# A change to a kernel

A Trainium2 kernel in raw Bass. Each change is traced through the code before it is run; then its result is given, and at the end why.

## The inputs

From the reference program:

~~~python
kernel_name = 'mk_decoder_postln_d1_seqx_r8_c9b5de'
~~~

The reference program's inputs, by name, type and shape:

~~~text
x: float32 [2, 512, 128]
ctx_1024: float32 [2, 32, 128]
L0_attn_Wq: float32 [128, 128]
L0_attn_bq: float32 [128]
L0_attn_Wk: float32 [128, 128]
L0_attn_bk: float32 [128]
L0_attn_Wv: float32 [128, 128]
L0_attn_bv: float32 [128]
L0_attn_Wo: float32 [128, 128]
L0_attn_bo: float32 [128]
L0_attn_rel_key: float32 [256, 8]
L0_xattn_ln_g: float32 [128]
L0_xattn_ln_b: float32 [128]
L0_xattn_Wq: float32 [128, 1024]
L0_xattn_Wkv: float32 [128, 2048]
L0_xattn_Wm: float32 [128, 1024]
L0_xattn_Wo: float32 [1024, 128]
L0_xattn_bo: float32 [128]
L0_ffn_wg: float32 [128, 8]
L0_ffn_W: float32 [8, 128, 128]
L0_ffn_b: float32 [8, 128]
~~~

## The kernel

This version passes the check below. Parts that the changes do not touch are left out, as marked.

~~~python
from contextlib import ExitStack
import concourse.bass as bass
from concourse import mybir
from concourse.alu_op_type import AluOpType as ALU
F32 = mybir.dt.float32
F32R = mybir.dt.float32r
BF16 = mybir.dt.bfloat16
ACT = mybir.ActivationFunctionType
AX = mybir.AxisListType
P = 128
NB, S, E = 2, 512, 128
T = S // P
EPS = 1e-5
NEG = -1e30
H, HD, REL = 16, 8, 256
QI = P // H
GI = 32
GT = GI // QI
G = S // GI
WIN = S - QI
TW = WIN + GI
SCALE_A = HD ** -0.5
def chunks(g):
    return -(-GI * (g + 1) // P)
TR0 = [sum(chunks(k) for k in range(g)) for g in range(G + 1)]
NTR = TR0[G]
assert NTR % 4 == 0
XD, M = 64, 32
NP = 8
KEYS = S + M
KH = KEYS // 2
NU = NP * T
SCALE_B = XD ** -0.5
NE, CAP = 8, NB * S // 8
EXPERT_BANKS = (0, 2, 6)
TT = NB * T
PREP_1 = (1, 3, 5, 7)
SETUP = (9, 11, 13)
WO_0, LN_0, APPLY_0, LN_1, APPLY_1, XN_0 = 17, 18, 20, 21, 23, 24
PIECES_0 = (25, 26, 27, 28)
LNS = ((0, "attention"), (0, "inner"), (1, "attention"), (1, "inner"), (0, "memories"), (1, "memories"))
LN_MORE = 2 * T + 1
LN_BEGIN, LN = 2 * T + 1, 3 * T + 1
N_LOADS_A, N_LOADS_B = 5, 9
OWN = (slice(0, XD), slice(XD, 2 * XD))
OTHER = OWN[::-1]
TOKENS = (slice(0, S), slice(M, KEYS))
MEMORIES = (slice(S, KEYS), slice(0, M))
MEM, Q, K, V = range(4)
A_PJ, V_PJ, G_PJ = 7, 10, 2
A_Q, A_K = 3, 6
V_MEM = 6
def decoder_layer(nc, x, ctx, wq, bq, wk, bk, wv, bv, wo, bo, rel, ln_g, ln_b, xwq, xwkv, xwm, xwo, xbo,
                  wg, we, be, out):
    with ExitStack() as stack:
        def sb(name, shape, dt=F32):
            return stack.enter_context(nc.sbuf_tensor(name, shape, dt))
        def sem(name):
            return stack.enter_context(nc.semaphore(name))
        ident = sb("ident", [P, P])
        ones_row = sb("ones_row", [1, P])
        ones_bf = sb("ones_bf", [P, P], BF16)
        before = sb("before", [P, P], BF16)
        head_mask = sb("head_mask", [P, H])
        quad_mask = sb("quad_mask", [P, 4])
        power = sb("power", [P, TT])
        rank = sb("rank", [P, NE])
        wqkv = sb("wqkv", [P, 3, E])
        wo_sb = sb("wo_sb", [P, E])
        bcols = sb("bcols", [P, 5])
        rows = sb("rows", [1, 3, E])
        rel_sb = sb("rel_sb", [P, REL // P, HD])
        rel_ext = sb("rel_ext", [HD, TW + QI])
        toep = sb("toep", [P, TW])
        xwo_sb = sb("xwo_sb", [P, NP, E])
        ctx_sb = sb("ctx_sb", [NB * M, E])
        ctxT = sb("ctxT", [P, NB * M])
        wg_sb = sb("wg_sb", [P, NE])
        we_sb = sb("we_sb", [P, NE, E])
        weT = sb("weT", [P, NE, E])
        be_sb = sb("be_sb", [NE, E])
        x_sb = [sb(f"x_sb{b}", [P, T, E]) for b in range(NB)]
        xT = sb("xT", [P, S])
        qT = [sb(f"qT{b}", [P, S]) for b in range(NB)]
        kT = [sb(f"kT{b}", [P, S]) for b in range(NB)]
        v_sb = [sb(f"v_sb{b}", [P, T, E]) for b in range(NB)]
        q_rep = sb("q_rep", [NB * QI * HD, H, S])
        q_heads = [sb(f"q_heads{k}", [P, GI, H]) for k in range(2)]
        q_pos = [sb(f"q_pos{k}", [P, GI, H]) for k in range(2)]
        prob_a = [sb(f"prob_a{k}", [P, GT, S]) for k in range(2)]
# ... lines 91 to 101 left out
        x2 = sb("x2", [P, TT, E])
# ... lines 103 to 115 left out
        x2T = sb("x2T", [P, TT * P])
        lg = sb("lg", [P, TT, NE])
        ex = sb("ex", [P, TT, NE])
        cand = sb("cand", [P, TT, NE])
        chosen = sb("chosen", [P, TT, NE])
        chosen_bf = sb("chosen_bf", [P, TT, NE], BF16)
        coef = sb("coef", [P, TT, NE])
        tok = sb("tok", [P, 5, TT])
        coefT = sb("coefT", [NE, TT * P])
        parts = [probT_a[:, k, :].rearrange("p (e n) -> p e n", n=E) for k in range(3)]
        y_out = sb("y_out", [P, TT, E])
        q_scratch = nc.dram_tensor("q_scratch", (NB, P, S), F32, kind="Internal").ap()
        bank = stack.enter_context(nc.psum_tensor("bank", [P, 8, 512], F32))
        ld_x, ld_q, ld_rel, ld_a, ld_b = [sem("ld_x0"), sem("ld_x1")], sem("ld_q"), sem("ld_rel"), sem("ld_a"), sem("ld_b")
        ld_pair = [sem("ld_pair0"), sem("ld_pair1")]
        sc_w, sc_r = sem("scratch_written"), sem("q_rep_loaded")
        g_const, v_set, pe_set, a_set = sem("g_const"), sem("v_set"), sem("pe_set"), sem("a_set")
        ld_toep = sem("toeplitz_loaded")
        pe_prep, v_prep, a_prep = sem("pe_prep"), sem("v_prep"), sem("a_prep")
        g_build = sem("g_build")
        pe_sa, v_maxa, a_expa, v_rca, v_na = sem("pe_scores_a"), sem("v_max_a"), sem("a_exp_a"), sem("v_recip_a"), sem("v_norm_a")
        pe_tra, v_eva, a_eva, pe_pva, v_oa = sem("pe_transposed_a"), sem("v_evac_a"), sem("a_evac_a"), sem("pe_pv_a"), sem("v_out_a")
        pe_wo, v_za, v_zb, v_ln, g_pow = sem("pe_wo"), sem("v_resid_a"), sem("v_resid_b"), sem("v_ln"), sem("g_pow")
        pe_xn, a_xn = sem("pe_xn"), sem("a_xn")
        pe_pj, a_pj, v_pj, g_pj = sem("pe_proj"), sem("a_proj"), sem("v_proj"), sem("g_proj")
        pe_sb, v_maxb, a_expb, v_rcb, v_nb, g_nb = sem("pe_scores_b"), sem("v_max_b"), sem("a_exp_b"), sem("v_recip_b"), sem("v_norm_b"), sem("g_norm_b")
        pe_trb, v_evb, v_evm, a_evb, pe_pvb, a_ob = sem("pe_transposed_b"), sem("v_evac_b"), sem("v_evac_mem"), sem("a_evac_b"), sem("pe_pv_b"), sem("a_out_b")
        pe_wob = sem("pe_wo_b")
        pe_m, v_m, a_m = sem("pe_moe"), sem("v_moe"), sem("a_moe")
# ... lines 145 to 150 left out
        def stand_alone(eng, name):
            eng.sem_inc(passed[name])
        block = stack.enter_context(nc.Block())
        @block.sync
        def _(sp):
            sp.dma_start(x_sb[0][:], x_rows[0]).then_inc(ld_x[0], 16)
            sp.dma_start(wqkv[:, 0, :], wq).then_inc(ld_q, 16)
            sp.dma_start(bcols[:, 0:1], bq.rearrange("(p a) -> p a", a=1)).then_inc(ld_q, 16)
            sp.dma_start(wqkv[:, 1, :], wk).then_inc(ld_a, 16)
            sp.dma_start(wqkv[:, 2, :], wv).then_inc(ld_a, 16)
            sp.dma_start(bcols[:, 1:2], bk.rearrange("(p a) -> p a", a=1)).then_inc(ld_a, 16)
            sp.dma_start(rows[:, 0, :], bv.rearrange("(a n) -> a n", a=1)).then_inc(ld_a, 16)
            sp.dma_start(rows[:, 1, :], bo.rearrange("(a n) -> a n", a=1)).then_inc(ld_a, 16)
            for b in range(NB):
                sp.wait_ge(a_prep, b + 1)
                sp.dma_start(q_scratch[b], qT[b][:]).then_inc(sc_w, 16)
                sp.wait_ge(sc_w, 16 * (b + 1))
                for i in range(b * QI, (b + 1) * QI):
                    sp.dma_start(q_rep[HD * i:HD * (i + 1), :, :],
                                 q_scratch[b].rearrange("(h d) i -> d h i", d=HD)).then_inc(sc_r, 16)
                if b == 0:
                    sp.dma_start(x_sb[1][:], x_rows[1]).then_inc(ld_x[1], 16)
                    sp.dma_start(wo_sb[:], wo).then_inc(ld_b, 16)
                    sp.dma_start(xwo_sb[:], xwo.rearrange("(c p) n -> p c n", p=P)).then_inc(ld_b, 16)
                    sp.dma_start(rows[:, 2, :], xbo.rearrange("(a n) -> a n", a=1)).then_inc(ld_b, 16)
                    sp.dma_start(bcols[:, 2:3], ln_g.rearrange("(p a) -> p a", a=1)).then_inc(ld_b, 16)
                    sp.dma_start(bcols[:, 3:4], ln_b.rearrange("(p a) -> p a", a=1)).then_inc(ld_b, 16)
                    sp.dma_start(ctx_sb[:], ctx.rearrange("b m e -> (b m) e")).then_inc(ld_b, 16)
                    sp.dma_start(wg_sb[:], wg).then_inc(ld_b, 16)
                    sp.dma_start(we_sb[:], we.rearrange("e f h -> f e h")).then_inc(ld_b, 16)
                    sp.dma_start(be_sb[:], be).then_inc(ld_b, 16)
            def load_pair(p, k):
                for j, src in enumerate((xwq[:, bass.ds(p * P, P)], xwkv[:, bass.ds(p * P, P)],
                                         xwkv[:, bass.ds(p * P + NP * P, P)], xwm[:, bass.ds(p * P, P)])):
                    sp.dma_start(w_pair[k][:, j, :], src).then_inc(ld_pair[k], 16)
            load_pair(0, 0)
            load_pair(1, 1)
            for b in range(NB):
                with sp.Fori(1 - b, NP // 2) as r:
                    for k in range(2):
                        sp.wait_ge(pe_pj, r * 8 + (b * 4 * NP + 4 * (k - 1)))
                        load_pair(r * 2 + k, k)
            for n in range(NB):
                sp.wait_ge(v_lnm, LN_MORE * (n + 1))
                sp.dma_start(out_rows[:, T * n:T * (n + 1), :], y_out[:, T * n:T * (n + 1), :]).then_inc(st_out, 16)
            sp.wait_ge(st_out, 16 * NB)
        @block.gpsimd
        def _(pool):
            def masked(out, base, mult, pattern, op, fill, n):
                pool.wait_ge(g_const, n)
                pool.affine_select(out=out, in_=out, compare_op=op, fill=fill, base=base, pattern=pattern,
                                   channel_multiplier=mult).then_inc(g_const, 1)
            pool.memset(ident[:], 0.0).then_inc(g_const, 1)
            masked(ident[:], 0, 1, [[-1, P]], ALU.not_equal, 1.0, 1)
            pool.memset(head_mask[:], 1.0).then_inc(g_const, 1)
            masked(head_mask[:], 0, 1, [[-HD, H]], ALU.is_ge, 0.0, 3)
            masked(head_mask[:], HD - 1, -1, [[HD, H]], ALU.is_ge, 0.0, 4)
            pool.memset(toep[:], 0.0).then_inc(g_const, 1)
            masked(toep[:], WIN - QI * HD, 1, [[-1, TW]], ALU.is_ge, NEG, 6)
            for k in range(2):
                pool.memset(q_pos[k][:], 0.0).then_inc(g_const, 1)
            pool.memset(ones_row[:], 1.0).then_inc(g_const, 1)
            for k in range(2):
                masked(q_pos[k][:].rearrange("p (t i) h -> p t i h", i=QI), -QI * HD, 1,
                       [[0, GT], [-1, QI], [0, H]], ALU.not_equal, 1.0, 9)
            pool.memset(power[:], -0.5).then_inc(g_const, 1)
            pool.memset(ones_bf[:], 1.0).then_inc(g_const, 1)
            pool.memset(before[:], 1.0).then_inc(g_const, 1)
            masked(before[:], -1, -1, [[1, P]], ALU.is_ge, 0.0, 15)
            pool.iota(rank[:], [[-1, NE]], base=NE, channel_multiplier=0, allow_small_or_imprecise_dtypes=True).then_inc(g_const, 1)
            def build(gg):
                k, b, g = gg % 2, gg // G, gg % G
                if g == 0:
                    pool.wait_ge(a_prep, b + 1)
                if gg >= 2:
                    pool.wait_ge(pe_sa, GT * (gg - 1))
                cols = qT[b][:, GI * g:GI * (g + 1)].unsqueeze(2).broadcast_to([P, GI, H])
                pool.tensor_tensor(q_heads[k][:], cols, head_mask[:].unsqueeze(1).broadcast_to([P, GI, H]),
                                   ALU.mult).then_inc(g_build, 1)
                if g == 0:
                    pool.wait_ge(sc_r, 16 * QI * (b + 1))
                if b > 0:
                    pool.wait_ge(g_build, 2 * gg + 1)
                n = QI * HD
                part = slice(n * b, n * (b + 1))
                rep = q_rep[part, :, GI * g:GI * (g + 1)].rearrange("p h (t i) -> p t i h", i=QI)
                pick = head_mask[part, QI * b:QI * (b + 1)].unsqueeze(1).unsqueeze(3).broadcast_to([n, GT, QI, H])
                pool.tensor_tensor(q_pos[k][0:n].rearrange("p (t i) h -> p t i h", i=QI), rep, pick,
                                   ALU.mult).then_inc(g_build, 1)
                if b > 0:
                    pool.wait_ge(g_build, 2 * gg + 2)
            def rsqrt(n):
                pool.wait_ge(v_ln, LN * n + LN_BEGIN)
                pool.tensor_tensor(rstd[:, 0:T], var_eps[:, 0:T], power[:, 0:T], ALU.pow).then_inc(g_pow, 1)
                pool.wait_ge(g_pow, n + 1)
            def normalise(u, i):
                pool.wait_ge(v_rcb, u * 2 + 1)
                stand_alone(pool, "pool")
                row = prob_b[i][:, 0, :]
                pool.tensor_scalar(row, row, stat_b[:, 2, 0:1], 1.0, ALU.mult,
                                   ALU.mult).then_inc(g_nb, 1)
# ... lines 252 to 257 left out
            def split_q(pg, k):
                pool.wait_ge(a_pj, pg * A_PJ + A_Q)
                for h in range(2):
                    if h == 1:
                        pool.wait_ge(g_pj, pg * G_PJ + 1)
                    stand_alone(pool, "pool")
                    pool.tensor_tensor(q_low[k][OWN[h], h, :], q_raw[OWN[h], :], q_high[k][OWN[h], h, :].bitcast(F32),
                                       ALU.subtract).then_inc(g_pj, 1)
                pool.wait_ge(g_pj, pg * G_PJ + 2)
            def unit(pg, k, it, slot=None):
                u = pg * 4 + it
                if slot != NB * NU - 1:
                    normalise(u + 1, 1 - it % 2)
                if it == 1 and (slot is None or slot < NB * NU - T):
                    pool.wait_ge(g_nb, u + 2)
                    split_q(pg + 1, 1 - k)
                if slot in (0, 1):
                    rsqrt(2 + slot)
                if slot == NU:
                    rsqrt(4)
# ... lines 278 to 289 left out
            for t in range(TT):
                part = parts[t % 3]
                pool.wait_ge(a_part, 4 * (t + 1))
                pool.tensor_tensor(part[:, 0:2, :], part[:, 0:2, :], part[:, 2:4, :], ALU.add).then_inc(g_sum, 1)
                pool.wait_ge(g_sum, 2 * t + 1)
                pool.tensor_tensor(part[:, 0, :], part[:, 0, :], part[:, 1, :], ALU.add).then_inc(g_sum, 1)
                if t == 5 or t == TT - 1:
                    b = int(t == TT - 1)
                    pool.wait_ge(v_lnm, LN_MORE * b + T + 1)
                    pool.tensor_tensor(rstd[:, T * b:T * (b + 1)], var_eps[:, T * b:T * (b + 1)],
                                       power[:, 0:T], ALU.pow).then_inc(g_powf, 1)
        @block.scalar
        def _(act):
            def copy(out, in_, done):
                act.activation(out, in_, ACT.Copy).then_inc(done, 1)
            act.dma_start(rel_sb[:], rel.rearrange("(c p) d -> p c d", p=P)).then_inc(ld_rel, 16)
            act.wait_ge(pe_set, 1)
            r_cols = bank[0:HD, 0, 0:REL]
            copy(rel_ext[:, REL:2 * REL], r_cols, a_set)
            act.activation(rel_ext[:, 0:REL], r_cols[:, 0:1].broadcast_to([HD, REL]), ACT.Copy).then_inc(a_set, 1)
            rest = TW + QI - 2 * REL
            act.activation(rel_ext[:, 2 * REL:], r_cols[:, REL - 1:REL].broadcast_to([HD, rest]), ACT.Copy).then_inc(a_set, 1)
            def prep_q(b, n):
                act.wait_ge(pe_prep, 4 * b + 2)
                act.activation(qT[b][:], bank[:, n, :], ACT.Identity, bias=bcols[:, 4:5],
                               scale=SCALE_A).then_inc(a_prep, 1)
            def xn_evac(b):
                act.wait_ge(pe_xn, b + 1)
                act.activation(xnT[b][:], bank[:, 7, :], ACT.Identity, bias=bcols[:, 3:4],
                               scale=bcols[:, 2:3]).then_inc(a_xn, 1)
            def exp_a(gg, t):
                act.wait_ge(v_maxa, GT * gg + t + 1)
                n = GI * (gg % G + 1)
                act.activation(prob_a[gg % 2][:, t, 0:n], bank[:, t, 0:n], ACT.Exp,
                               bias=stat_a[:, 0, gg % 2, t:t + 1], scale=1.0,
                               accum_out=stat_a[:, 1, gg % 2, t:t + 1]).then_inc(a_expa, 1)
            def piece(pg, k, j):
                act.wait_ge(pe_pj, pg * 4 + (j + 1))
                if j == Q:
                    act.activation(q_raw[:], bank[:, 7, :], ACT.Copy, scale=SCALE_B).then_inc(a_pj, 1)
                    for h in range(2):
                        act.activation(q_high[k][OWN[h], h, :], bank[OWN[h], 7, :], ACT.Copy,
                                       scale=SCALE_B).then_inc(a_pj, 1)
                if j == K:
                    copy(k_raw[:], bank[:, 7, :], a_pj)
                    for h in range(2):
                        copy(k_split[k][OWN[h], h, TOKENS[h]], bank[OWN[h], 7, :], a_pj)
                if j == V:
                    copy(v_pair[k][:], bank[:, 7, :].rearrange("p (t n) -> p t n", n=P), a_pj)
            def exp_b(u, h, i):
                act.wait_ge(v_maxb, u * 2 + (h + 1))
                act.activation(prob_b[i][:, h, :].rearrange("p (c n) -> p c n", c=2), bank[:, 2 * h:2 * h + 2, 0:KH],
                               ACT.Exp, bias=stat_b[:, 0, h:h + 1], scale=1.0,
                               accum_out=stat_b[:, 1, h:h + 1]).then_inc(a_expb, 1)
            act.wait_ge(v_set, 1)
            prep_q(0, 4)
            act.wait_ge(a_set, 3)
            act.wait_ge(g_const, 7)
            for i in range(QI):
                act.dma_start(toep[HD * i:HD * (i + 1), :],
                             rel_ext[:, QI - 1 - i:QI - 1 - i + TW]).then_inc(ld_toep, 16)
            for t in range(GT):
                exp_a(0, t)
            for gg in range(NB * G):
                if gg == PREP_1[1]:
                    prep_q(1, 7)
                if gg in SETUP:
                    n = SETUP.index(gg)
                    act.wait_ge(pe_set, n + 2)
                    if n < 2:
                        copy(weT[:, 4 * n:4 * n + 4, :], bank[:, 7, :].rearrange("p (e f) -> p e f", f=E), a_set)
                    else:
                        copy(ctxT[:], bank[:, 7, 0:NB * M], a_set)
                if gg == XN_0:
                    act.wait_ge(ld_b, 16 * N_LOADS_B)
                    xn_evac(0)
                if gg in PIECES_0[Q:]:
# ... lines 367 to 369 left out
                for t in range(GT):
# ... lines 371 to 375 left out
                    if t < chunks(gg % G) and n % 2 == 1:
                        rows_n = min(P, GI * (gg % G + 1) - P * t)
                        act.wait_ge(pe_tra, n + 1)
                        copy(probT_a[0:rows_n, t, :], bank[0:rows_n, 5, :], a_eva)
            def unit(pg, k, it, slot=None):
                u = pg * 4 + it
                last = slot == NB * NU - 1
                act.wait_ge(pe_trb, u * 2 + 2)
                copy(probT_b[1][:], bank[:, 5, :].rearrange("p (c n) -> p c n", n=P), a_evb)
                if not last:
                    exp_b(u + 1, 0, 1 - it % 2)
                    exp_b(u + 1, 1, 1 - it % 2)
                act.wait_ge(pe_pvb, u + 1)
                p = slot // T % NP if slot is not None else pg - pg_row[0]
                copy(outT_b[:, bass.ds(p, 1), it * P:(it + 1) * P], bank[:, 6, 0:P].unsqueeze(1), a_ob)
                if it != 2 and (slot is None or slot < NB * NU - T):
                    piece(pg + 1, 1 - k, (Q, K, None, V)[it])
                if slot == 3:
                    xn_evac(1)
# ... lines 395 to 398 left out
                    unit(b * NP, 0, it, b * NU + it)
                with act.Fori(0, NP // 2 - 1) as r:
                    for k in (1, 0):
                        for it in range(T):
                            unit(r * 2 + (b * NP + 2 - k), k, it)
                for it in range(T):
                    unit(b * NP + NP - 1, 1, it, b * NU + NU - T + it)
            for b in range(NB):
                act.wait_ge(pe_m, 2 * b + 1)
                copy(x2T[:, b * S:(b + 1) * S], bank[:, b, :], a_m)
            act.wait_ge(v_m, 2)
            act.activation(ex[:], lg[:], ACT.Exp).then_inc(a_m, 1)
            act.wait_ge(v_m, 10)
            def scaled_parts(t):
                act.wait_ge(pe_y, t + 1)
                if t >= 3:
                    act.wait_ge(v_fin, 2 * (t - 3) + 1)
                for e in range(4):
                    act.activation(parts[t % 3][:, e, :], bank[:, EXPERT_BANKS[t % 3] + 1, e * E:(e + 1) * E], ACT.Copy,
                                   scale=coef[:, t, 4 + e:5 + e]).then_inc(a_part, 1)
            scaled_parts(0)
            act.wait_ge(pe_m, 6)
            for b in range(NB):
                copy(coefT[:, b * S:(b + 1) * S], bank[0:NE, 4 + b, :], a_m)
# ... lines 423 to 425 left out
        def _(pe):
            def transpose_to(out, in_, k=P):
                return pe.transpose(out, in_, ident[0:k, 0:k])
            def add_bias(n, row):
                return pe.matmul(bank[:, n, :], ones_row[:], rows[:, row, :].unsqueeze(1).broadcast_to([1, T, E]),
                                 start=False, stop=True, skip_group_check=True)
            pe.wait_ge(ld_rel, 16)
            pe.wait_ge(g_const, 2)
            for c in range(REL // P):
                last = transpose_to(bank[0:HD, 0, c * P:(c + 1) * P], rel_sb[:, c, :])
            last.then_inc(pe_set, 1)
            def setup(n):
                if n == 0:
                    pe.wait_ge(ld_b, 16 * N_LOADS_B)
                    pe.wait_ge(v_prep, 6)
                else:
                    pe.wait_ge(a_set, n + 3)
                if n < 2:
                    for e in range(4):
                        last = transpose_to(bank[:, 7, e * E:(e + 1) * E], we_sb[:, 4 * n + e, :])
                else:
                    last = transpose_to(bank[:, 7, 0:NB * M], ctx_sb[:], NB * M)
                last.then_inc(pe_set, 1)
            def prep_x(b):
                pe.wait_ge(ld_x[b], 16)
                for t in range(T):
                    last = transpose_to(bank[:, 7, t * P:(t + 1) * P], x_sb[b][:, t, :])
                last.then_inc(pe_prep, 1)
            def prep(b, j, n):
                if j < 2:
                    pe.matmul(bank[:, n, :], wqkv[:, j, :], xT[:], start=True, stop=True).then_inc(pe_prep, 1)
                else:
                    for t in range(T):
                        pe.matmul(bank[:, n, t * E:(t + 1) * E], xT[:, t * P:(t + 1) * P], wqkv[:, 2, :],
                                  start=(t == 0), stop=False, skip_group_check=True)
                    add_bias(n, 0).then_inc(pe_prep, 1)
            def scores_a(gg, t):
                b, g = gg // G, gg % G
                if t == 0:
                    pe.wait_ge(g_build, 2 * (gg + 1))
                if g == 0 and t == 0:
                    pe.wait_ge(v_prep, b * 3 + 2)
                if gg == 0 and t == 0:
                    pe.wait_ge(ld_toep, 16 * QI)
                if gg > 0:
                    pe.wait_ge(a_expa, GT * (gg - 1) + t + 1)
                n = GI * (g + 1)
                first = WIN - (GI * g + QI * t)
                tile = slice(QI * t, QI * (t + 1))
                pe.matmul(bank[:, t, 0:n], q_heads[gg % 2][:, tile, :], kT[b][:, 0:n], start=True, stop=False)
                pe.matmul(bank[:, t, 0:n], q_pos[gg % 2][:, tile, :], toep[:, first:first + n],
                          start=False, stop=True).then_inc(pe_sa, 1)
            def evacuated(n):
                pe.wait_ge((v_eva, a_eva)[n % 2], n // 2 + 1)
            def transposes_a(gg, c):
                g = gg % G
                n = gg // G * NTR + TR0[g] + c
                if c == 0:
                    pe.wait_ge(v_na, GT * (gg + 1))
                if gg == 0 and c == 0:
                    pe.wait_ge(a_prep, 1)
                    pe.wait_ge(v_prep, 3)
                if n >= 2:
                    evacuated(n - 2)
# ... lines 490 to 494 left out
            def pv_a(gg, c):
# ... lines 496 to 499 left out
                if gg == G and c == 0:
                    pe.wait_ge(v_prep, 6)
                rows_n = min(P, GI * (g + 1) - P * c)
                for q in range(4):
# ... lines 504 to 509 left out
            def wo_a(b):
                pe.wait_ge(v_oa, 2 * G * (b + 1))
                for t in range(T):
                    pe.matmul(bank[:, 7, t * E:(t + 1) * E], outT_a[b][:, t * P:(t + 1) * P], wo_sb[:],
                              start=(t == 0), stop=False, skip_group_check=True)
                add_bias(7, 1).then_inc(pe_wo, 1)
            def xn_transposes(b):
                pe.wait_ge(v_ln, LN * (2 * b + 2))
                for t in range(T):
                    last = transpose_to(bank[:, 7, t * P:(t + 1) * P], x1n[:, t, :])
                last.then_inc(pe_xn, 1)
            def piece(pg, k, row, j, n=7, tiles=range(T)):
                first = isinstance(pg, int) and pg == 0
                if j == MEM:
# ... lines 524 to 526 left out
                    pe.matmul(bank[0:M, n, 3 * P:4 * P], memories, w_pair[k][:, 3, :], start=True,
                              stop=True).then_inc(pe_pj, 1)
                if j == Q:
                    if not first:
                        pe.wait_ge(a_pj, pg * A_PJ)
                    pe.matmul(bank[:, n, :], w_pair[k][:, 0, :], xnT[row][:], start=True, stop=True).then_inc(pe_pj, 1)
                if j == K:
                    pe.wait_ge(a_pj, pg * A_PJ + A_Q)
                    pe.matmul(bank[:, n, :], w_pair[k][:, 1, :], xnT[row][:], start=True, stop=True).then_inc(pe_pj, 1)
                if j == V:
                    if tiles[0] == 0:
# ... lines 538 to 541 left out
                    if tiles[-1] == T - 1:
                        last.then_inc(pe_pj, 1)
            def scores_b(pg, k, it, h, u=None):
                if h == 0 and u is not None:
                    pe.wait_ge(a_expb, u * 2 + 1)
                if it == 0 and h == 0:
                    pe.wait_ge(v_pj, pg * V_PJ + V_PJ)
                    pe.wait_ge(g_pj, pg * G_PJ + G_PJ)
                for c in range(2):
                    for q in (q_high, q_low):
                        last = pe.matmul(bank[:, 2 * h + c, 0:KH], q[k][:, h, it * P:(it + 1) * P],
                                         k_split[k][:, h, c * KH:(c + 1) * KH], start=(q is q_high), stop=(q is q_low))
                last.then_inc(pe_sb, 1)
            prep_x(0)
            pe.wait_ge(v_prep, 1)
            pe.wait_ge(ld_q, 2 * 16)
            prep(0, 0, 4)
            pe.wait_ge(ld_a, 16 * N_LOADS_A)
            prep(0, 1, 5)
            pe.wait_ge(g_const, 10)
            prep(0, 2, 6)
            pe.wait_ge(a_set, 3)
            for t in range(GT):
                scores_a(0, t)
            for gg in range(NB * G):
                if gg == PREP_1[0]:
                    prep_x(1)
                if gg == PREP_1[1]:
                    pe.wait_ge(v_prep, 4)
                    prep(1, 0, 7)
                if gg == PREP_1[2]:
                    pe.wait_ge(a_prep, 2)
                    prep(1, 1, 7)
                if gg == PREP_1[3]:
                    pe.wait_ge(v_prep, 5)
                    prep(1, 2, 7)
                if gg in SETUP:
                    setup(SETUP.index(gg))
                if gg == WO_0:
                    pe.wait_ge(a_set, 6)
                    wo_a(0)
                if gg == XN_0:
                    xn_transposes(0)
                if gg in PIECES_0:
                    if gg == PIECES_0[0]:
                        pe.wait_ge(a_xn, 1)
                    if gg == PIECES_0[Q]:
                        pe.wait_ge(v_pj, V_MEM)
                    piece(0, 0, 0, PIECES_0.index(gg))
# ... lines 591 to 594 left out
                if gg == NB * G - 1:
                    pe.wait_ge(v_set, 8)
                    pe.wait_ge(a_expa, NB * G * GT)
                for t in range(GT):
# ... lines 599 to 607 left out
            def wo_b(pairs, tiles):
                for p in pairs:
                    for t in tiles:
                        pe.matmul(bank[:, 7, t * E:(t + 1) * E], outT_b[:, p, t * P:(t + 1) * P],
                                  xwo_sb[:, p, :], start=(p == 0 and t == 0), stop=False, skip_group_check=True)
            def unit(pg, k, row, it, slot=None):
                u = pg * 4 + it
                def next_scores(h):
                    if it < T - 1:
                        scores_b(pg, k, it + 1, h, u)
                    elif slot != NB * NU - 1:
                        scores_b(pg + 1, 1 - k, 0, h, u)
# ... lines 620 to 677 left out
                with pe.Fori(0, NP // 2 - 1) as r:
                    for k in (1, 0):
                        for it in range(T):
                            unit(r * 2 + (b * NP + 2 - k), k, b, it)
                for it in range(T):
                    unit(b * NP + NP - 1, 1, b, it, b * NU + NU - T + it)
            pe.wait_ge(a_ob, NB * NU)
            wo_b((NP - 1, ), range(T))
            add_bias(7, 2).then_inc(pe_wob, 1)
            for b in range(NB):
                pe.wait_ge(v_ln, (len(LNS) - 1 + b) * LN)
                for t in range(T):
                    last = transpose_to(bank[:, b, t * P:(t + 1) * P], x2[:, b * T + t, :])
                last.then_inc(pe_m, 1)
                pe.wait_ge(a_m, b + 1)
                for t in range(b * T, (b + 1) * T):
                    last = pe.matmul(bank[:, 4, t * NE:(t + 1) * NE], x2T[:, t * P:(t + 1) * P], wg_sb[:],
                                     start=True, stop=True)
                last.then_inc(pe_m, 1)
            def experts(t):
                if t >= 3:
                    pe.wait_ge(v_acc, 4 * (t - 2))
                    pe.wait_ge(a_part, 4 * (t - 2))
                for c in range(2):
                    last = pe.matmul(bank[:, EXPERT_BANKS[t % 3] + c, :], x2T[:, t * P:(t + 1) * P],
                                     weT[:, 4 * c:4 * c + 4, :].rearrange("p e f -> p (e f)"), start=True, stop=True)
                last.then_inc(pe_y, 1)
            experts(0)
            pe.wait_ge(v_m, 8)
            pe.wait_ge(g_const, 17)
            for t in range(TT - 1):
                pe.matmul(bank[:, 5, (t + 1) * NE:TT * NE], ones_bf[:],
                          chosen_bf[:, t:t + 1, :].broadcast_to([P, TT - 1 - t, NE]),
                          start=(t == 0), stop=False, skip_group_check=True)
            pe.matmul(bank[:, 5, 0:TT * NE], before[:], chosen_bf[:].rearrange("p t e -> p (t e)"),
                      start=False, stop=True, skip_group_check=True).then_inc(pe_m, 1)
            experts(1)
            pe.wait_ge(v_zb, NB)
            experts(2)
            pe.wait_ge(v_m, 10)
            for t in range(TT):
                last = transpose_to(bank[0:NE, 4 + t // 4, (t % 4) * P:(t % 4 + 1) * P], coef[:, t, :])
            last.then_inc(pe_m, 1)
            pe.wait_ge(a_m, 5)
            for t in range(TT):
                last = pe.matmul(bank[:, 4 + t // 4, (t % 4) * P:(t % 4 + 1) * P], coefT[:, t * P:(t + 1) * P],
                                 be_sb[:], start=True, stop=True)
            last.then_inc(pe_m, 1)
            for t in range(3, TT):
                experts(t)
        @block.vector
        def _(dve):
            dve.wait_ge(ld_q, 2 * 16)
            dve.tensor_scalar(bcols[:, 4:5], bcols[:, 0:1], SCALE_A, None, ALU.mult).then_inc(v_set, 1)
            dve.wait_ge(g_const, 5)
            dve.tensor_reduce(quad_mask[:], head_mask[:].rearrange("p (c q) -> p q c", q=4), AX.X,
                              ALU.add).then_inc(v_set, 1)
            def prep_x(b):
                dve.wait_ge(pe_prep, b * 4 + 1)
                dve.tensor_copy(xT[:], bank[:, 7, :]).then_inc(v_prep, 1)
            def prep_k(b, n):
                dve.wait_ge(pe_prep, b * 4 + 3)
                dve.tensor_scalar(kT[b][:], bank[:, n, :], bcols[:, 1:2], None, ALU.add).then_inc(v_prep, 1)
            def prep_v(b, n):
                dve.wait_ge(pe_prep, b * 4 + 4)
                dve.tensor_copy(v_sb[b][:], bank[:, n, :].rearrange("p (t e) -> p t e", e=E)).then_inc(v_prep, 1)
            def max_a(gg, t):
                dve.wait_ge(pe_sa, GT * gg + t + 1)
                dve.tensor_reduce(stat_a[:, 0, gg % 2, t:t + 1], bank[:, t, 0:GI * (gg % G + 1)], AX.X, ALU.max,
                                  negate=True).then_inc(v_maxa, 1)
            def normalise_a(gg, t):
                dve.wait_ge(a_expa, GT * gg + t + 1)
                dve.reciprocal(stat_a[:, 2, gg % 2, t:t + 1], stat_a[:, 1, gg % 2, t:t + 1]).then_inc(v_rca, 1)
                dve.wait_ge(v_rca, GT * gg + t + 1)
                row = prob_a[gg % 2][:, t, 0:GI * (gg % G + 1)]
                dve.tensor_scalar(row, row, stat_a[:, 2, gg % 2, t:t + 1], None, ALU.mult).then_inc(v_na, 1)
            def ln_begin(i, src):
                v0 = LN * i
                for t in range(T):
                    dve.bn_stats(stats[:, t, :], src[:, t, :]).then_inc(v_ln, 1)
                for t in range(T):
                    dve.wait_ge(v_ln, v0 + t + 1)
                    dve.bn_aggr(moments[:, t, :], stats[:, t, :]).then_inc(v_ln, 1)
                dve.wait_ge(v_ln, v0 + 2 * T)
                dve.tensor_scalar(var_eps[:, 0:T], moments[:, 0:T, 1], EPS, None, ALU.add).then_inc(v_ln, 1)
            def ln_apply(i, src, out):
                dve.wait_ge(g_pow, i + 1)
                for t in range(T):
                    dve.tensor_scalar(out[:, t, :], src[:, t, :], moments[:, t, 0:1], rstd[:, t:t + 1],
                                      ALU.subtract, ALU.mult).then_inc(v_ln, 1)
                dve.wait_ge(v_ln, LN * (i + 1))
            def row_tiles(tile, b):
                return tile[:, b * T:(b + 1) * T, :]
            def residual_a(b):
                dve.wait_ge(pe_wo, b + 1)
                dve.tensor_tensor(row_tiles(z, b), bank[:, 7, :].rearrange("p (t e) -> p t e", e=E), x_sb[b][:],
                                  ALU.add).then_inc(v_za, 1)
                dve.wait_ge(v_za, b + 1)
            def residual_b(b):
                dve.wait_ge(pe_wob, b + 1)
                dve.tensor_tensor(row_tiles(z, b), bank[:, 7, :].rearrange("p (t e) -> p t e", e=E), x1[b][:],
                                  ALU.add).then_inc(v_zb, 1)
                dve.wait_ge(v_zb, b + 1)
            def piece(pg, k, j, n=7):
# ... lines 782 to 802 left out
            def max_b(u, h):
                dve.wait_ge(pe_sb, u * 2 + (h + 1))
                dve.tensor_reduce(stat_b[:, 0, h:h + 1], bank[:, 2 * h:2 * h + 2, 0:KH], AX.XY, ALU.max,
                                  negate=True).then_inc(v_maxb, 1)
            def recip_b(u, h, i):
                dve.wait_ge(a_expb, u * 2 + (h + 1))
                dve.reciprocal(stat_b[:, 2, h:h + 1], stat_b[:, 1, h:h + 1]).then_inc(v_rcb, 1)
                if h == 1:
                    dve.wait_ge(v_rcb, u * 2 + 2)
                    stand_alone(dve, "dve")
                    dve.tensor_scalar(prob_b[i][:, 1, :], prob_b[i][:, 1, :], stat_b[:, 2, 1:2], None, ALU.mult).then_inc(v_nb, 1)
            def take_out(gg):
                b, g = gg // G, gg % G
                dve.wait_ge(pe_pva, gg + 1)
                dve.tensor_tensor(o_masked[:], bank[:, 6, 0:P].rearrange("p (i q) -> p i q", q=4),
                                  quad_mask[:].unsqueeze(1).broadcast_to([P, GI, 4]), ALU.mult).then_inc(v_oa, 1)
                dve.wait_ge(v_oa, 2 * gg + 1)
                dve.tensor_reduce(outT_a[b][:, GI * g:GI * (g + 1)], o_masked[:], AX.X, ALU.add).then_inc(v_oa, 1)
# ... lines 821 to 874 left out
            def unit(pg, k, it, slot=None):
                u = pg * 4 + it
                last = slot == NB * NU - 1
                projects = slot is None or slot < NB * NU - T
                if not last:
                    max_b(u + 1, 0)
                dve.wait_ge(pe_trb, u * 2 + 1)
                dve.tensor_copy(probT_b[0][:], bank[:, 4, :].rearrange("p (c n) -> p c n", n=P)).then_inc(v_evb, 1)
                if slot == 0:
                    residual_a(1)
                if slot == NU:
                    residual_b(0)
                dve.wait_ge(pe_trb, u * 2 + 2)
                dve.tensor_copy(probTm[:], bank[0:2 * M, 6, P:2 * P]).then_inc(v_evm, 1)
                if projects and it == 0:
                    piece(pg + 1, 1 - k, MEM, 6)
                if not last:
                    max_b(u + 1, 1)
                if projects and it == 2:
                    piece(pg + 1, 1 - k, K)
                if not last:
                    recip_b(u + 1, 0, 1 - it % 2)
                    recip_b(u + 1, 1, 1 - it % 2)
                if projects and it == 1:
                    piece(pg + 1, 1 - k, Q)
                if slot == 0:
                    ln_begin(2, row_tiles(z, 1))
                if slot == 1:
                    ln_apply(2, row_tiles(z, 1), x1[1])
                    ln_begin(3, x1[1])
                if slot == 2:
                    ln_apply(3, x1[1], x1n)
                if slot == NU:
                    ln_begin(4, row_tiles(z, 0))
                if slot == NU + 2:
                    ln_apply(4, row_tiles(z, 0), row_tiles(x2, 0))
# ... lines 911 to 922 left out
            def step(ins, n):
                ins.then_inc(v_m, 1)
                dve.wait_ge(v_m, n)
            def over_experts(col):
                return tok[:, col, :].unsqueeze(2).broadcast_to([P, TT, NE])
# ... lines 928 to 950 left out
            def accumulate(t, e):
                if e == 0:
                    dve.wait_ge(pe_y, t + 1)
                else:
                    dve.wait_ge(v_acc, 4 * t + e)
                y = bank[:, EXPERT_BANKS[t % 3], e * E:(e + 1) * E]
                dve.scalar_tensor_tensor(out=z[:, t, :], in0=y, scalar=coef[:, t, e:e + 1],
                                         in1=(z if e else x2)[:, t, :], op0=ALU.mult,
                                         op1=ALU.add).then_inc(v_acc, 1)
# ... lines 960 to 972 left out
            def last_ln_begin(b):
                for t in range(b * T, (b + 1) * T):
                    dve.wait_ge(v_lnf, t + 1)
                    dve.bn_aggr(moments[:, t, :], stats[:, t, :]).then_inc(v_lnm, 1)
                dve.wait_ge(v_lnm, LN_MORE * b + T)
                dve.tensor_scalar(var_eps[:, b * T:(b + 1) * T], moments[:, b * T:(b + 1) * T, 1], EPS, None,
                                  ALU.add).then_inc(v_lnm, 1)
            def last_ln_apply(b):
                dve.wait_ge(g_powf, b + 1)
                for t in range(b * T, (b + 1) * T):
                    dve.tensor_scalar(y_out[:, t, :], z[:, t, :], moments[:, t, 0:1], rstd[:, t:t + 1],
                                      ALU.subtract, ALU.mult).then_inc(v_lnm, 1)
# ... lines 985 to 996 left out
_INS = ['x', 'ctx_1024', 'L0_attn_Wq', 'L0_attn_bq', 'L0_attn_Wk', 'L0_attn_bk', 'L0_attn_Wv', 'L0_attn_bv',
        'L0_attn_Wo', 'L0_attn_bo', 'L0_attn_rel_key', 'L0_xattn_ln_g', 'L0_xattn_ln_b', 'L0_xattn_Wq',
        'L0_xattn_Wkv', 'L0_xattn_Wm', 'L0_xattn_Wo', 'L0_xattn_bo', 'L0_ffn_wg', 'L0_ffn_W', 'L0_ffn_b']
def kernel(**inputs):
# ... lines 1001 to 1005 left out
    for name in _INS:
        a = np.ascontiguousarray(inputs[name])
        arrays[f"in_{name}"] = a
        args.append(nc.dram_tensor(f"in_{name}", a.shape, mybir.dt.from_np(a.dtype), kind="ExternalInput").ap())
    out = nc.dram_tensor("out_x", (NB, S, E), F32, kind="ExternalOutput").ap()
# ... lines 1011 to 1013 left out
~~~

## The check

Each version is built for the chip and then run in the instruction-level simulator with its race detector on. The run must end, and the outputs must be finite and agree with the reference within bounds. A version can fail by a data race, a semaphore race, a deadlock, NaN or inf, wrong values, a read of memory that it has not written, or a refusal by the build. The simulator fills memory that was never written with NaN and refuses most reads of bytes that still belong to an earlier tile.

## Change 1, to the kernel above

~~~diff
--- before.py
+++ after.py
@@ -32,7 +32,8 @@
 NU = NP * T
 SCALE_B = XD ** -0.5
 NE, CAP = 8, NB * S // 8
-EXPERT_BANKS = (0, 2, 6)
+EXPERT_BANKS = (2, 0, 6)
+X2T_BANKS = (0, 5)
 TT = NB * T
 PREP_1 = (1, 3, 5, 7)
 SETUP = (9, 11, 13)
@@ -41,12 +42,13 @@
 LNS = ((0, "attention"), (0, "inner"), (1, "attention"), (1, "inner"), (0, "memories"), (1, "memories"))
 LN_MORE = 2 * T + 1
 LN_BEGIN, LN = 2 * T + 1, 3 * T + 1
-N_LOADS_A, N_LOADS_B = 5, 9
+N_LOADS_A, N_LOADS_B = 6, 9
 OWN = (slice(0, XD), slice(XD, 2 * XD))
 OTHER = OWN[::-1]
 TOKENS = (slice(0, S), slice(M, KEYS))
 MEMORIES = (slice(S, KEYS), slice(0, M))
 MEM, Q, K, V = range(4)
+Q_REP_PARTS = ((slice(0, P), slice(P, S)), (slice(0, S), ))
 A_PJ, V_PJ, G_PJ = 7, 10, 2
 A_Q, A_K = 3, 6
 V_MEM = 6
@@ -67,10 +69,12 @@
         rank = sb("rank", [P, NE])
         wqkv = sb("wqkv", [P, 3, E])
         wo_sb = sb("wo_sb", [P, E])
-        bcols = sb("bcols", [P, 5])
+        bcols = sb("bcols", [P, 6])
+        rel0_row = sb("rel0_row", [1, H, HD])
         rows = sb("rows", [1, 3, E])
         rel_sb = sb("rel_sb", [P, REL // P, HD])
         rel_ext = sb("rel_ext", [HD, TW + QI])
+        minus_rel0 = sb("minus_rel0", [HD, 1])
         toep = sb("toep", [P, TW])
         xwo_sb = sb("xwo_sb", [P, NP, E])
         ctx_sb = sb("ctx_sb", [NB * M, E])
@@ -123,13 +127,13 @@
         tok = sb("tok", [P, 5, TT])
         coefT = sb("coefT", [NE, TT * P])
         parts = [probT_a[:, k, :].rearrange("p (e n) -> p e n", n=E) for k in range(3)]
-        y_out = sb("y_out", [P, TT, E])
+        y_out = prob_a[0][:].rearrange("p t n -> p (t n)")[:, 0:TT * E].rearrange("p (t e) -> p t e", e=E)
         q_scratch = nc.dram_tensor("q_scratch", (NB, P, S), F32, kind="Internal").ap()
         bank = stack.enter_context(nc.psum_tensor("bank", [P, 8, 512], F32))
         ld_x, ld_q, ld_rel, ld_a, ld_b = [sem("ld_x0"), sem("ld_x1")], sem("ld_q"), sem("ld_rel"), sem("ld_a"), sem("ld_b")
         ld_pair = [sem("ld_pair0"), sem("ld_pair1")]
         sc_w, sc_r = sem("scratch_written"), sem("q_rep_loaded")
-        g_const, v_set, pe_set, a_set = sem("g_const"), sem("v_set"), sem("pe_set"), sem("a_set")
+        g_const, v_set, v_bias, pe_set, a_set = sem("g_const"), sem("v_set"), sem("v_bias"), sem("pe_set"), sem("a_set")
         ld_toep = sem("toeplitz_loaded")
         pe_prep, v_prep, a_prep = sem("pe_prep"), sem("v_prep"), sem("a_prep")
         g_build = sem("g_build")
@@ -159,15 +163,19 @@
             sp.dma_start(wqkv[:, 1, :], wk).then_inc(ld_a, 16)
             sp.dma_start(wqkv[:, 2, :], wv).then_inc(ld_a, 16)
             sp.dma_start(bcols[:, 1:2], bk.rearrange("(p a) -> p a", a=1)).then_inc(ld_a, 16)
+            sp.dma_start(rel0_row[:], rel[0:1, :].unsqueeze(1).broadcast_to([1, H, HD])).then_inc(ld_a, 16)
             sp.dma_start(rows[:, 0, :], bv.rearrange("(a n) -> a n", a=1)).then_inc(ld_a, 16)
             sp.dma_start(rows[:, 1, :], bo.rearrange("(a n) -> a n", a=1)).then_inc(ld_a, 16)
             for b in range(NB):
                 sp.wait_ge(a_prep, b + 1)
-                sp.dma_start(q_scratch[b], qT[b][:]).then_inc(sc_w, 16)
-                sp.wait_ge(sc_w, 16 * (b + 1))
-                for i in range(b * QI, (b + 1) * QI):
-                    sp.dma_start(q_rep[HD * i:HD * (i + 1), :, :],
-                                 q_scratch[b].rearrange("(h d) i -> d h i", d=HD)).then_inc(sc_r, 16)
+                parts_of_row = Q_REP_PARTS[b]
+                for part in parts_of_row:
+                    sp.dma_start(q_scratch[b, :, part], qT[b][:, part]).then_inc(sc_w, 16)
+                for n, part in enumerate(parts_of_row):
+                    sp.wait_ge(sc_w, 16 * (len(parts_of_row) if n or b else 1) + 16 * len(Q_REP_PARTS[0]) * b)
+                    for i in range(b * QI, (b + 1) * QI):
+                        sp.dma_start(q_rep[HD * i:HD * (i + 1), :, part],
+                                     q_scratch[b, :, part].rearrange("(h d) i -> d h i", d=HD)).then_inc(sc_r, 16)
                 if b == 0:
                     sp.dma_start(x_sb[1][:], x_rows[1]).then_inc(ld_x[1], 16)
                     sp.dma_start(wo_sb[:], wo).then_inc(ld_b, 16)
@@ -227,8 +235,8 @@
                 cols = qT[b][:, GI * g:GI * (g + 1)].unsqueeze(2).broadcast_to([P, GI, H])
                 pool.tensor_tensor(q_heads[k][:], cols, head_mask[:].unsqueeze(1).broadcast_to([P, GI, H]),
                                    ALU.mult).then_inc(g_build, 1)
-                if g == 0:
-                    pool.wait_ge(sc_r, 16 * QI * (b + 1))
+                if gg in (0, P // GI, G):
+                    pool.wait_ge(sc_r, 16 * QI * (1 + (0, P // GI, G).index(gg)))
                 if b > 0:
                     pool.wait_ge(g_build, 2 * gg + 1)
                 n = QI * HD
@@ -305,10 +313,14 @@
             act.dma_start(rel_sb[:], rel.rearrange("(c p) d -> p c d", p=P)).then_inc(ld_rel, 16)
             act.wait_ge(pe_set, 1)
             r_cols = bank[0:HD, 0, 0:REL]
-            copy(rel_ext[:, REL:2 * REL], r_cols, a_set)
-            act.activation(rel_ext[:, 0:REL], r_cols[:, 0:1].broadcast_to([HD, REL]), ACT.Copy).then_inc(a_set, 1)
+            act.activation(minus_rel0[:], r_cols[:, 0:1], ACT.Copy, scale=-1.0).then_inc(a_set, 1)
+            act.wait_ge(a_set, 1)
+            def less_rel0(out, in_):
+                act.activation(out, in_, ACT.Identity, bias=minus_rel0[:], scale=1.0).then_inc(a_set, 1)
+            less_rel0(rel_ext[:, REL:2 * REL], r_cols)
+            less_rel0(rel_ext[:, 0:REL], r_cols[:, 0:1].broadcast_to([HD, REL]))
             rest = TW + QI - 2 * REL
-            act.activation(rel_ext[:, 2 * REL:], r_cols[:, REL - 1:REL].broadcast_to([HD, rest]), ACT.Copy).then_inc(a_set, 1)
+            less_rel0(rel_ext[:, 2 * REL:], r_cols[:, REL - 1:REL].broadcast_to([HD, rest]))
             def prep_q(b, n):
                 act.wait_ge(pe_prep, 4 * b + 2)
                 act.activation(qT[b][:], bank[:, n, :], ACT.Identity, bias=bcols[:, 4:5],
@@ -343,7 +355,7 @@
                                accum_out=stat_b[:, 1, h:h + 1]).then_inc(a_expb, 1)
             act.wait_ge(v_set, 1)
             prep_q(0, 4)
-            act.wait_ge(a_set, 3)
+            act.wait_ge(a_set, 4)
             act.wait_ge(g_const, 7)
             for i in range(QI):
                 act.dma_start(toep[HD * i:HD * (i + 1), :],
@@ -405,7 +417,7 @@
                     unit(b * NP + NP - 1, 1, it, b * NU + NU - T + it)
             for b in range(NB):
                 act.wait_ge(pe_m, 2 * b + 1)
-                copy(x2T[:, b * S:(b + 1) * S], bank[:, b, :], a_m)
+                copy(x2T[:, b * S:(b + 1) * S], bank[:, X2T_BANKS[b], :], a_m)
             act.wait_ge(v_m, 2)
             act.activation(ex[:], lg[:], ACT.Exp).then_inc(a_m, 1)
             act.wait_ge(v_m, 10)
@@ -439,7 +451,7 @@
                     pe.wait_ge(ld_b, 16 * N_LOADS_B)
                     pe.wait_ge(v_prep, 6)
                 else:
-                    pe.wait_ge(a_set, n + 3)
+                    pe.wait_ge(a_set, n + 4)
                 if n < 2:
                     for e in range(4):
                         last = transpose_to(bank[:, 7, e * E:(e + 1) * E], we_sb[:, 4 * n + e, :])
@@ -470,10 +482,13 @@
                 if gg > 0:
                     pe.wait_ge(a_expa, GT * (gg - 1) + t + 1)
                 n = GI * (g + 1)
-                first = WIN - (GI * g + QI * t)
+                q0 = GI * g + QI * t
                 tile = slice(QI * t, QI * (t + 1))
-                pe.matmul(bank[:, t, 0:n], q_heads[gg % 2][:, tile, :], kT[b][:, 0:n], start=True, stop=False)
-                pe.matmul(bank[:, t, 0:n], q_pos[gg % 2][:, tile, :], toep[:, first:first + n],
+                near = max(0, q0 - REL)
+                if near:
+                    pe.matmul(bank[:, t, 0:near], q_heads[gg % 2][:, tile, :], kT[b][:, 0:near], start=True, stop=True)
+                pe.matmul(bank[:, t, near:n], q_heads[gg % 2][:, tile, :], kT[b][:, near:n], start=True, stop=False)
+                pe.matmul(bank[:, t, near:n], q_pos[gg % 2][:, tile, :], toep[:, WIN - q0 + near:WIN - q0 + n],
                           start=False, stop=True).then_inc(pe_sa, 1)
             def evacuated(n):
                 pe.wait_ge((v_eva, a_eva)[n % 2], n // 2 + 1)
@@ -557,10 +572,11 @@
             pe.wait_ge(ld_q, 2 * 16)
             prep(0, 0, 4)
             pe.wait_ge(ld_a, 16 * N_LOADS_A)
+            pe.wait_ge(g_const, 10)
+            pe.matmul(bank[:, 1, 0:1], rel0_row[:].rearrange("a h d -> a (h d)"), ones_row[:, 0:1], start=True, stop=True)
             prep(0, 1, 5)
-            pe.wait_ge(g_const, 10)
             prep(0, 2, 6)
-            pe.wait_ge(a_set, 3)
+            pe.wait_ge(a_set, 4)
             for t in range(GT):
                 scores_a(0, t)
             for gg in range(NB * G):
@@ -578,7 +594,7 @@
                 if gg in SETUP:
                     setup(SETUP.index(gg))
                 if gg == WO_0:
-                    pe.wait_ge(a_set, 6)
+                    pe.wait_ge(a_set, 7)
                     wo_a(0)
                 if gg == XN_0:
                     xn_transposes(0)
@@ -684,16 +700,6 @@
             pe.wait_ge(a_ob, NB * NU)
             wo_b((NP - 1, ), range(T))
             add_bias(7, 2).then_inc(pe_wob, 1)
-            for b in range(NB):
-                pe.wait_ge(v_ln, (len(LNS) - 1 + b) * LN)
-                for t in range(T):
-                    last = transpose_to(bank[:, b, t * P:(t + 1) * P], x2[:, b * T + t, :])
-                last.then_inc(pe_m, 1)
-                pe.wait_ge(a_m, b + 1)
-                for t in range(b * T, (b + 1) * T):
-                    last = pe.matmul(bank[:, 4, t * NE:(t + 1) * NE], x2T[:, t * P:(t + 1) * P], wg_sb[:],
-                                     start=True, stop=True)
-                last.then_inc(pe_m, 1)
             def experts(t):
                 if t >= 3:
                     pe.wait_ge(v_acc, 4 * (t - 2))
@@ -702,7 +708,17 @@
                     last = pe.matmul(bank[:, EXPERT_BANKS[t % 3] + c, :], x2T[:, t * P:(t + 1) * P],
                                      weT[:, 4 * c:4 * c + 4, :].rearrange("p e f -> p (e f)"), start=True, stop=True)
                 last.then_inc(pe_y, 1)
-            experts(0)
+            for b in range(NB):
+                pe.wait_ge(v_ln, (len(LNS) - 1 + b) * LN)
+                for t in range(T):
+                    last = transpose_to(bank[:, X2T_BANKS[b], t * P:(t + 1) * P], x2[:, b * T + t, :])
+                last.then_inc(pe_m, 1)
+                pe.wait_ge(a_m, b + 1)
+                for t in range(b * T, (b + 1) * T):
+                    last = pe.matmul(bank[:, 4, t * NE:(t + 1) * NE], x2T[:, t * P:(t + 1) * P], wg_sb[:],
+                                     start=True, stop=True)
+                last.then_inc(pe_m, 1)
+                experts(b)
             pe.wait_ge(v_m, 8)
             pe.wait_ge(g_const, 17)
             for t in range(TT - 1):
@@ -711,7 +727,6 @@
                           start=(t == 0), stop=False, skip_group_check=True)
             pe.matmul(bank[:, 5, 0:TT * NE], before[:], chosen_bf[:].rearrange("p t e -> p (t e)"),
                       start=False, stop=True, skip_group_check=True).then_inc(pe_m, 1)
-            experts(1)
             pe.wait_ge(v_zb, NB)
             experts(2)
             pe.wait_ge(v_m, 10)
@@ -737,7 +752,10 @@
                 dve.tensor_copy(xT[:], bank[:, 7, :]).then_inc(v_prep, 1)
             def prep_k(b, n):
                 dve.wait_ge(pe_prep, b * 4 + 3)
-                dve.tensor_scalar(kT[b][:], bank[:, n, :], bcols[:, 1:2], None, ALU.add).then_inc(v_prep, 1)
+                if b == 0:
+                    dve.tensor_tensor(bcols[:, 5:6], bank[:, 1, 0:1], bcols[:, 1:2], ALU.add).then_inc(v_bias, 1)
+                    dve.wait_ge(v_bias, 1)
+                dve.tensor_scalar(kT[b][:], bank[:, n, :], bcols[:, 5:6], None, ALU.add).then_inc(v_prep, 1)
             def prep_v(b, n):
                 dve.wait_ge(pe_prep, b * 4 + 4)
                 dve.tensor_copy(v_sb[b][:], bank[:, n, :].rearrange("p (t e) -> p t e", e=E)).then_inc(v_prep, 1)
~~~

### Trace

1. The hunks, in order.
- `EXPERT_BANKS = (2, 0, 6)` and `X2T_BANKS = (0, 5)`: PSUM banks of the last phase.
- `N_LOADS_A` becomes 6, with a new load of `rel0_row` on `ld_a`.
- `Q_REP_PARTS`: columns 0:128 and 128:512 for b=0, one part for b=1.
- `bcols` widens to 6; `rel0_row` and `minus_rel0` are new.
- `y_out` becomes a view of `prob_a[0]`; `v_bias` is new.
- SP: the scratch write and `q_rep` loads go by parts, on `sc_w` and `sc_r`.
- Pool: `sc_r` waits at gg 0, 4, 16.
- ACT: `rel_ext` less column 0; `a_set` rises by one more.
- ACT and PE: the x2 transposes move between banks.
- PE: `scores_a` is split at `near`; a one-column matmul goes into bank 1; `experts(0)` and `experts(1)` move into the b loop.
- DVE: `prep_k` adds column 5 of `bcols`.

2. Expert banks. Can a transpose or expert output overwrite something unread? For b=0, x2 goes to bank 0, ACT copies it (`a_m` 1), PE waits for that, the gate goes to bank 4 and `experts(0)` to banks 2 and 3. For b=1, x2 goes to bank 5, `a_m` 2 is awaited, and `experts(1)` takes banks 0 and 1. Bank 0's reader finished at `a_m` 1. The old score readers of banks 0 to 3 precede the final `a_ob` count, which PE awaited. The rank matmuls use bank 5 after `v_m` 8, with its copy already awaited. `experts(2)` still follows `v_zb`, which protects bank 7. `experts(3)` reuses banks 2 and 3 behind `v_acc` 4 and `a_part` 4. Pending reads are covered.

3. Removed positions of `experts`. For t < 3 the function has no wait of its own. Tiles 0 and 1 both lie in the first half of `x2T`, covered by `a_m` 1. `pe_y` still counts t in order. `pe_m` still goes 1, 2, 3, 4, 5. The DVE lines that read the gate results are partly left out, but the gate order is unchanged.

4. Load count. `ld_a` now has wk, wv, bk, rel0, bv, bo: six loads, and the wait is 96, the full total. `rel0_row` is [1, 16, 8], and its source `rel[0:1, :]` is repeated over 16 heads; only the source repeats, which is allowed.

5. The new matmul. `rel0_row` as [1, 128] stationary and `ones_row[:, 0:1]` give a [128, 1] output in bank 1. `ones_row` is the tenth `g_const` increment (ident 1 and 2, head mask 3 to 5, toep 6 and 7, q_pos 8 and 9), and `g_const` 10 is now awaited before it. It carries no increment, but `prep(0, 1, 5)` follows and increments `pe_prep` to 3; the Trainium skill states that matmuls complete in program order. DVE awaits 3, reads one PSUM operand and `bcols[:, 1:2]`, writes column 5, and awaits `v_bias` 1 before using it. At b=1 column 5 is kept. `scores_a(0, 0)` waits `v_prep` 2, which comes after the DVE read of bank 1, so `scores_a(0, 1)` cannot collide with it.

6. `a_set`. `minus_rel0` makes 1 and is awaited before it serves as bias. Three `less_rel0` make 4; ACT and PE await 4. `setup(0)`'s copy makes 5, and `setup(1)` awaits 1+4=5; its copy makes 6, and `setup(2)` awaits 6; `ctxT` makes 7, and WO_0 awaits 7. Every count agrees.

7. Values of the scores. With gg=0, t=0: q0=0, near=0, and the toep slice is 504:536, as before. With g=8, t=1: q0=264, near=8, n=288; columns 0:8 get only q·k, columns 8:288 get toep 248:528. With g=15, t=3: q0=504, near=248, n=512; toep 248:512. The skipped columns lie over 256 behind every query of the tile, where `rel_ext` is column 0 less itself, zero; rel[0] now sits in the k bias. The mask only touches later keys. Does the second `start=True` hurt the first region? It clears bits over the bank, not data, and nothing accumulates on 0:near afterwards. The third matmul adds onto bits just set.

8. `y_out`. `prob_a[0]` has 4·512=2048 floats a partition; the view takes 1024 as [8, 128]. Its last printed readers belong to the self-attention stage, far ahead of `last_ln_apply`, which is behind `g_powf`, `v_lnm` and the experts. Lines 91 to 115 are partly left out, so another alias there cannot be examined. Nothing printed conflicts.

9. SP scratch for b=0. The lines are `for part in parts_of_row: sp.dma_start(q_scratch[b, :, part], qT[b][:, part]).then_inc(sc_w, 16)`. Both writes are issued with no wait between. Then n=0 waits `16 * (len(parts_of_row) if n or b else 1) + 0` = 16; n=1 waits 32. For b=1 it is 16+32=48, the total of three writes.

10. Does 16 mean that the first write landed? Two DMAs are in flight on one semaphore, whose total may reach 32. The Trainium skill's DMA page says each participating engine posts its own +1, and that a wait of this shape can pass before the earlier DMA has fully landed because the later one's early completions fill the count. For instance, 12 increments from columns 0:128 and 4 from 128:512 make 16. The `q_rep` loads would then read columns 0:128 of DRAM rows not yet written. Sharing the SP queue does not repair it: that page denies completion order between DMAs of one queue. So the wait at 16 can be met by different increments, and no later line closes it.

11. `sc_r` has the same shape. SP issues eight loads of part 0, waits only `sc_w` 32, then issues eight loads of part 1. Pool at gg=0 waits 16·8·1=128 while up to 256 can be in flight, so part 1's increments may fill it. At gg=4 the wait is 256, the full sum so far. Could the b=1 loads mix into that 256? They need `a_prep` 2, reached by `prep_q(1, 7)` at ACT's gg=3. That ACT point does not await build 4, so they may overlap the wait at 256 too. Before the change, 128 was the whole amount issued: `a_prep` 2 lay behind scores that needed build 0, hence `sc_r` 128.

12. Weighing. Bank moves, counts, algebra and the view all close on printed lines. The faults are the partial waits: `sc_w` 16 is met first, then `sc_r` 128, then 256. They exist by structure, independent of timing, and a detector that checks which increments can satisfy a wait should object at the first. The unordered read of `q_scratch` is the same fault seen as a data race. The forecast is a semaphore race; the remaining doubt is whether the detector treats one queue's DMAs as completing in order.

Verdict before the run: it fails with a semaphore race (chance of passing: 17 in 100).

### Result

The version failed with a semaphore race.

~~~text
SemaphoreRace: SP (I-65) waits for semaphore $108 scratch_written >= 16, which can be met by SP (I-62) (incremented it to 16) and also by SP (I-63) (incremented it to 32): on hardware the wait may pass after either.
~~~

## Why change 1 failed

Another version passed the same check. Against the failing version:

~~~diff
--- before.py
+++ after.py
@@ -48,7 +48,7 @@
 TOKENS = (slice(0, S), slice(M, KEYS))
 MEMORIES = (slice(S, KEYS), slice(0, M))
 MEM, Q, K, V = range(4)
-Q_REP_PARTS = ((slice(0, P), slice(P, S)), (slice(0, S), ))
+Q_REP_PARTS = ((0, slice(0, P)), (0, slice(P, S)), (1, slice(0, S)))
 A_PJ, V_PJ, G_PJ = 7, 10, 2
 A_Q, A_K = 3, 6
 V_MEM = 6
@@ -132,7 +132,7 @@
         bank = stack.enter_context(nc.psum_tensor("bank", [P, 8, 512], F32))
         ld_x, ld_q, ld_rel, ld_a, ld_b = [sem("ld_x0"), sem("ld_x1")], sem("ld_q"), sem("ld_rel"), sem("ld_a"), sem("ld_b")
         ld_pair = [sem("ld_pair0"), sem("ld_pair1")]
-        sc_w, sc_r = sem("scratch_written"), sem("q_rep_loaded")
+        sc_w, sc_r = [[sem(f"{name}{n}") for n in range(len(Q_REP_PARTS))] for name in ("scratch_written", "q_rep_loaded")]
         g_const, v_set, v_bias, pe_set, a_set = sem("g_const"), sem("v_set"), sem("v_bias"), sem("pe_set"), sem("a_set")
         ld_toep = sem("toeplitz_loaded")
         pe_prep, v_prep, a_prep = sem("pe_prep"), sem("v_prep"), sem("a_prep")
@@ -168,14 +168,15 @@
             sp.dma_start(rows[:, 1, :], bo.rearrange("(a n) -> a n", a=1)).then_inc(ld_a, 16)
             for b in range(NB):
                 sp.wait_ge(a_prep, b + 1)
-                parts_of_row = Q_REP_PARTS[b]
-                for part in parts_of_row:
-                    sp.dma_start(q_scratch[b, :, part], qT[b][:, part]).then_inc(sc_w, 16)
-                for n, part in enumerate(parts_of_row):
-                    sp.wait_ge(sc_w, 16 * (len(parts_of_row) if n or b else 1) + 16 * len(Q_REP_PARTS[0]) * b)
-                    for i in range(b * QI, (b + 1) * QI):
-                        sp.dma_start(q_rep[HD * i:HD * (i + 1), :, part],
-                                     q_scratch[b, :, part].rearrange("(h d) i -> d h i", d=HD)).then_inc(sc_r, 16)
+                for n, (row, part) in enumerate(Q_REP_PARTS):
+                    if row == b:
+                        sp.dma_start(q_scratch[b, :, part], qT[b][:, part]).then_inc(sc_w[n], 16)
+                for n, (row, part) in enumerate(Q_REP_PARTS):
+                    if row == b:
+                        sp.wait_ge(sc_w[n], 16)
+                        for i in range(b * QI, (b + 1) * QI):
+                            sp.dma_start(q_rep[HD * i:HD * (i + 1), :, part],
+                                         q_scratch[b, :, part].rearrange("(h d) i -> d h i", d=HD)).then_inc(sc_r[n], 16)
                 if b == 0:
                     sp.dma_start(x_sb[1][:], x_rows[1]).then_inc(ld_x[1], 16)
                     sp.dma_start(wo_sb[:], wo).then_inc(ld_b, 16)
@@ -235,8 +236,9 @@
                 cols = qT[b][:, GI * g:GI * (g + 1)].unsqueeze(2).broadcast_to([P, GI, H])
                 pool.tensor_tensor(q_heads[k][:], cols, head_mask[:].unsqueeze(1).broadcast_to([P, GI, H]),
                                    ALU.mult).then_inc(g_build, 1)
-                if gg in (0, P // GI, G):
-                    pool.wait_ge(sc_r, 16 * QI * (1 + (0, P // GI, G).index(gg)))
+                for n, (row, part) in enumerate(Q_REP_PARTS):
+                    if row == b and part.start == GI * g:
+                        pool.wait_ge(sc_r[n], 16 * QI)
                 if b > 0:
                     pool.wait_ge(g_build, 2 * gg + 1)
                 n = QI * HD
~~~

In the failing version SP issues both scratch writes of b=0 back to back, `sp.dma_start(q_scratch[b, :, part], qT[b][:, part]).then_inc(sc_w, 16)`, with no wait between. It then waits `16 * (len(parts_of_row) if n or b else 1)`, which is 16 for n=0. Two increments of 16 are outstanding, 32 in all, so the wait is meant for the first write but the second can supply or complete the count. The message names exactly this: SP (I-65) waits for `scratch_written` >= 16, met by I-62 or by I-63. The rule is in the message and in the Trainium skill's DMA page: two DMAs in flight on one semaphore can fill a partial count before the earlier has landed, and one issuing queue gives no completion order.

The repair gives each part its own semaphore, `sc_w[n]`, with a wait for its whole 16. It does the same for the loads: `sc_r[n]`, awaited at `16 * QI`, the full sum of eight DMAs. That cures the order; it does not merely silence the check.

A run on a chip could give wrong values: the `q_rep` loads may read columns 0:128 of `q_scratch` before they land, since the skill page reports stale data from this pattern. Not run on a chip. The passing kernel was protected by one write per row and a wait for everything issued.

The trace in hindsight. Steps 9 and 10 decided it: two writes on `sc_w`, a wait at 16, a possible total of 32. Step 9's counts recompute to 16, 32 and 48. Step 11's loads recompute to 128 for each of three parts, so its waits are 128, 256 and 384 and the first two are partial sums; the claim that b=1 loads may overlap the 256 wait was not run. The doubt in step 12, whether the detector takes one queue's DMAs as completing in order, is settled for the partial wait at 16: there it does not. Step 11's second fault is absent from the passing version, which awaits `sc_r[n]` in full. Step 8 rested partly on left-out lines; the passing version keeps that view of `prob_a[0]`.

To carry over. When one DMA is split into parts on a shared semaphore, compare each wait with everything that can be in flight by then; a wait below that sum does not identify which part has landed, unless the increments it does not count are ordered after the wait or after the increments it counts.
